# Extra TensorE matmuls in the opening of the attention phase to keep the PE clock up

A Trainium2 kernel in raw Bass, reviewed for correctness before it was run.

## The reference

~~~python
import numpy as np
import jax
import jax.numpy as jnp
def _softmax(x, axis=-1):
    return jax.nn.softmax(x, axis=axis)
def _gelu(x):
    return jax.nn.gelu(x, approximate=True)
def _silu(x):
    return jax.nn.silu(x)
def _sigmoid(x):
    return jax.nn.sigmoid(x)
def _layernorm(x, axis=-1, eps=1e-05):
    m = jnp.mean(x, axis=axis, keepdims=True)
    v = jnp.var(x, axis=axis, keepdims=True)
    return (x - m) / jnp.sqrt(v + eps)
def _scatter_add(tgt, idx, src, axis=0):
    return tgt.at[idx].add(src)
def _segment_sum(src, seg, n):
    return jax.ops.segment_sum(src, seg, n)
kernel_name = 'mk_seq_preln_d1_jaxref_r8_b267dd'
def setup_inputs(seed: int=0):
    np.random.seed(seed)
    _w = jnp.asarray
    def _L0_attn_setup():
        import jax, jax.numpy as jnp
        import numpy as np
        def _lru_forward(u, nu_log, theta_log, gamma_log, B_re, B_im, C_re, C_im, D):
            Lambda_mod = jnp.exp(-jnp.exp(nu_log))
            theta = jnp.exp(theta_log)
            Lam = Lambda_mod * jnp.cos(theta) + 1j * (Lambda_mod * jnp.sin(theta))
            gamma = jnp.exp(gamma_log)
            Bc = B_re + 1j * B_im
            Cc = C_re + 1j * C_im
            Bu = jnp.einsum('blh,nh->bln', u.astype(jnp.complex64), Bc) * gamma
            a = jnp.broadcast_to(Lam, Bu.shape)
            def combine(e1, e2):
                a1, b1 = e1
                a2, b2 = e2
                return (a1 * a2, a2 * b1 + b2)
            _, x = jax.lax.associative_scan(combine, (a, Bu), axis=1)
            y = jnp.einsum('bln,on->blo', x, Cc).real + jnp.einsum('blh,oh->blo', u, D)
            return y
        key = jax.random.key(seed)
        ks = jax.random.split(key, 9)
        Bb, L, H, N = (8, 256, 128, 64)
        rmin, rmax, max_phase = (0.0, 1.0, 6.283)
        u = jax.random.normal(ks[0], (Bb, L, H), jnp.float32)
        u1 = jax.random.uniform(ks[1], (N,), jnp.float32, 0.0001, 1.0)
        nu_log = jnp.log(-0.5 * jnp.log(u1 * (rmax + rmin) * (rmax - rmin) + rmin ** 2))
        u2 = jax.random.uniform(ks[2], (N,), jnp.float32, 0.0001, 1.0)
        theta_log = jnp.log(max_phase * u2)
        Lambda_mod = jnp.exp(-jnp.exp(nu_log))
        gamma_log = jnp.log(jnp.sqrt(1.0 - Lambda_mod ** 2))
        B_re = jax.random.normal(ks[3], (N, H), jnp.float32) / np.float32(np.sqrt(2 * H))
        B_im = jax.random.normal(ks[4], (N, H), jnp.float32) / np.float32(np.sqrt(2 * H))
        C_re = jax.random.normal(ks[5], (H, N), jnp.float32) / np.float32(np.sqrt(N))
        C_im = jax.random.normal(ks[6], (H, N), jnp.float32) / np.float32(np.sqrt(N))
        D = jax.random.normal(ks[7], (H, H), jnp.float32) / np.float32(np.sqrt(H))
        return dict(u=u, nu_log=nu_log, theta_log=theta_log, gamma_log=gamma_log, B_re=B_re, B_im=B_im, C_re=C_re, C_im=C_im, D=D)
    _L0_attn_in = _L0_attn_setup()
    def _L0_ffn_setup():
        import jax, jax.numpy as jnp
        import numpy as np
        EPS = 1e-05
        TOP_K = 2
        def _rmsnorm(x, w):
            xf = x.astype(jnp.float32)
            rms = jax.lax.rsqrt(jnp.mean(xf * xf, axis=-1, keepdims=True) + EPS)
            return (xf * rms).astype(x.dtype) * w
        def _attention(x, wq, wk, wv, wo, num_heads=16):
            B, S, H = x.shape
            D = H // num_heads
            q = (x @ wq.T).reshape(B, S, num_heads, D)
            k = (x @ wk.T).reshape(B, S, num_heads, D)
            v = (x @ wv.T).reshape(B, S, num_heads, D)
            scale = 1.0 / jnp.sqrt(jnp.float32(D)).astype(x.dtype)
            scores = jnp.einsum('bqhd,bkhd->bhqk', q, k) * scale
            probs = jax.nn.softmax(scores, axis=-1)
            out = jnp.einsum('bhqk,bkhd->bqhd', probs, v).reshape(B, S, H)
            return out @ wo.T
        def _moe(x, gate_w, w1, w2, w3):
            B, S, H = x.shape
            xf = x.reshape(-1, H)
            logits = xf @ gate_w.T
            rw, sel = jax.lax.top_k(logits, TOP_K)
            rw = jax.nn.softmax(rw.astype(jnp.float32), axis=-1).astype(x.dtype)
            E = gate_w.shape[0]
            out = jnp.zeros_like(xf)
            for e in range(E):
                we = jnp.sum(jnp.where(sel == e, rw, 0.0), axis=-1)
                h = jax.nn.silu(xf @ w1[e].T) * (xf @ w3[e].T)
                out = out + h @ w2[e].T * we[:, None]
            return out.reshape(B, S, H)
        key = jax.random.key(seed)
        ks = jax.random.split(key, 10)
        H, I, E, NH = (128, 256, 8, 16)
        B, S = (2, 256)
        s = 0.02
        return {'x': jax.random.normal(ks[0], (B, S, H), jnp.float32), 'ln1_w': jnp.ones((H,), jnp.float32), 'ln2_w': jnp.ones((H,), jnp.float32), 'wq': jax.random.normal(ks[1], (H, H), jnp.float32) * s, 'wk': jax.random.normal(ks[2], (H, H), jnp.float32) * s, 'wv': jax.random.normal(ks[3], (H, H), jnp.float32) * s, 'wo': jax.random.normal(ks[4], (H, H), jnp.float32) * s, 'gate_w': jax.random.normal(ks[5], (E, H), jnp.float32) * s, 'w1': jax.random.normal(ks[6], (E, I, H), jnp.float32) * s, 'w2': jax.random.normal(ks[7], (E, H, I), jnp.float32) * s, 'w3': jax.random.normal(ks[8], (E, I, H), jnp.float32) * s}
    _L0_ffn_in = _L0_ffn_setup()
    _d = {'L0_attn_u': _L0_attn_in['u'], 'L0_attn_nu_log': _L0_attn_in['nu_log'], 'L0_attn_theta_log': _L0_attn_in['theta_log'], 'L0_attn_gamma_log': _L0_attn_in['gamma_log'], 'L0_attn_B_re': _L0_attn_in['B_re'], 'L0_attn_B_im': _L0_attn_in['B_im'], 'L0_attn_C_re': _L0_attn_in['C_re'], 'L0_attn_C_im': _L0_attn_in['C_im'], 'L0_attn_D': _L0_attn_in['D'], 'L0_ffn_ln1_w': _L0_ffn_in['ln1_w'], 'L0_ffn_ln2_w': _L0_ffn_in['ln2_w'], 'L0_ffn_wq': _L0_ffn_in['wq'], 'L0_ffn_wk': _L0_ffn_in['wk'], 'L0_ffn_wv': _L0_ffn_in['wv'], 'L0_ffn_wo': _L0_ffn_in['wo'], 'L0_ffn_gate_w': _L0_ffn_in['gate_w'], 'L0_ffn_w1': _L0_ffn_in['w1'], 'L0_ffn_w2': _L0_ffn_in['w2'], 'L0_ffn_w3': _L0_ffn_in['w3']}
    _x0 = _d['L0_attn_u']
    _d['L0_attn_u'] = jax.random.normal(jax.random.fold_in(jax.random.key(seed), 1), (4, 1024, 128), dtype=_x0.dtype)
    del _x0
    return _d
def reference(L0_attn_u, L0_attn_nu_log, L0_attn_theta_log, L0_attn_gamma_log, L0_attn_B_re, L0_attn_B_im, L0_attn_C_re, L0_attn_C_im, L0_attn_D, L0_ffn_ln1_w, L0_ffn_ln2_w, L0_ffn_wq, L0_ffn_wk, L0_ffn_wv, L0_ffn_wo, L0_ffn_gate_w, L0_ffn_w1, L0_ffn_w2, L0_ffn_w3):
    def _L0_attn_ref(u, nu_log, theta_log, gamma_log, B_re, B_im, C_re, C_im, D):
        import jax, jax.numpy as jnp
        import numpy as np
        def _lru_forward(u, nu_log, theta_log, gamma_log, B_re, B_im, C_re, C_im, D):
            Lambda_mod = jnp.exp(-jnp.exp(nu_log))
            theta = jnp.exp(theta_log)
            Lam = Lambda_mod * jnp.cos(theta) + 1j * (Lambda_mod * jnp.sin(theta))
            gamma = jnp.exp(gamma_log)
            Bc = B_re + 1j * B_im
            Cc = C_re + 1j * C_im
            Bu = jnp.einsum('blh,nh->bln', u.astype(jnp.complex64), Bc) * gamma
            a = jnp.broadcast_to(Lam, Bu.shape)
            def combine(e1, e2):
                a1, b1 = e1
                a2, b2 = e2
                return (a1 * a2, a2 * b1 + b2)
            _, x = jax.lax.associative_scan(combine, (a, Bu), axis=1)
            y = jnp.einsum('bln,on->blo', x, Cc).real + jnp.einsum('blh,oh->blo', u, D)
            return y
        return _lru_forward(u, nu_log, theta_log, gamma_log, B_re, B_im, C_re, C_im, D)
    def _L0_ffn_ref(x, ln1_w, ln2_w, wq, wk, wv, wo, gate_w, w1, w2, w3):
        import jax, jax.numpy as jnp
        import numpy as np
        EPS = 1e-05
        TOP_K = 2
        def _rmsnorm(x, w):
            xf = x.astype(jnp.float32)
            rms = jax.lax.rsqrt(jnp.mean(xf * xf, axis=-1, keepdims=True) + EPS)
            return (xf * rms).astype(x.dtype) * w
        def _attention(x, wq, wk, wv, wo, num_heads=16):
            B, S, H = x.shape
            D = H // num_heads
            q = (x @ wq.T).reshape(B, S, num_heads, D)
            k = (x @ wk.T).reshape(B, S, num_heads, D)
            v = (x @ wv.T).reshape(B, S, num_heads, D)
            scale = 1.0 / jnp.sqrt(jnp.float32(D)).astype(x.dtype)
            scores = jnp.einsum('bqhd,bkhd->bhqk', q, k) * scale
            probs = jax.nn.softmax(scores, axis=-1)
            out = jnp.einsum('bhqk,bkhd->bqhd', probs, v).reshape(B, S, H)
            return out @ wo.T
        def _moe(x, gate_w, w1, w2, w3):
            B, S, H = x.shape
            xf = x.reshape(-1, H)
            logits = xf @ gate_w.T
            rw, sel = jax.lax.top_k(logits, TOP_K)
            rw = jax.nn.softmax(rw.astype(jnp.float32), axis=-1).astype(x.dtype)
            E = gate_w.shape[0]
            out = jnp.zeros_like(xf)
            for e in range(E):
                we = jnp.sum(jnp.where(sel == e, rw, 0.0), axis=-1)
                h = jax.nn.silu(xf @ w1[e].T) * (xf @ w3[e].T)
                out = out + h @ w2[e].T * we[:, None]
            return out.reshape(B, S, H)
        h = x + _attention(_rmsnorm(x, ln1_w), wq, wk, wv, wo)
        h = h + _moe(_rmsnorm(h, ln2_w), gate_w, w1, w2, w3)
        return h
    x = L0_attn_u
    x = x + _L0_attn_ref(_layernorm(x, axis=-1), L0_attn_nu_log, L0_attn_theta_log, L0_attn_gamma_log, L0_attn_B_re, L0_attn_B_im, L0_attn_C_re, L0_attn_C_im, L0_attn_D)
    x = x + _L0_ffn_ref(_layernorm(x, axis=-1), L0_ffn_ln1_w, L0_ffn_ln2_w, L0_ffn_wq, L0_ffn_wk, L0_ffn_wv, L0_ffn_wo, L0_ffn_gate_w, L0_ffn_w1, L0_ffn_w2, L0_ffn_w3)
    return x
_drawn_inputs = setup_inputs
def setup_inputs(seed=0):
    import zlib
    import numpy as np
    out = dict(_drawn_inputs(seed))
    spreads = {'L0_ffn_ln1_w': (1.0, 0.6), 'L0_ffn_ln2_w': (1.0, 0.6)}
    factors = {'L0_ffn_wq': 8.0,
     'L0_ffn_wk': 8.0,
     'L0_ffn_wv': 8.0,
     'L0_ffn_wo': 8.0,
     'L0_ffn_gate_w': 8.0,
     'L0_ffn_w1': 8.0,
     'L0_ffn_w2': 8.0,
     'L0_ffn_w3': 8.0}
    for name, (base, spread) in spreads.items():
        noise = np.random.default_rng([zlib.crc32(name.encode()), seed]).standard_normal(out[name].shape)
        drawn = base * np.exp(spread * noise) if base else spread * noise
        out[name] = jnp.asarray(drawn.astype(out[name].dtype))
    for name, factor in factors.items():
        out[name] = (out[name] * factor).astype(out[name].dtype)
    return out
~~~

## The kernel before

This version passed the check below.

Parts that the change does not touch are left out, as marked.

~~~python
from contextlib import ExitStack
import numpy as np
import concourse.bass as bass
from concourse import mybir
F32 = mybir.dt.float32
BF16 = mybir.dt.bfloat16
F32R = mybir.dt.float32r
I32 = mybir.dt.int32
U32 = mybir.dt.uint32
ALU = mybir.AluOpType
ACT = mybir.ActivationFunctionType
AX_X = mybir.AxisListType.X
P = 128
B, L, H = 4, 1024, 128
NS = 64
NH, HD = 16, 8
NE, INTER = 8, 256
TILES = L // P
HQ = 4
NQ = NH // HQ
QUADS = B * NQ
HALF = 512
PARTS = 2
CROSS = PARTS * PARTS * HD
ROWS = CROSS + PARTS
ODD = 64
VW = 32
BLOCKS = B * L // HALF
IC = INTER // P
EPS = 1e-5
ROUND = 1.5 * 2.0 ** 23
TWO_PI = (6.28125, 0.0019350051879882812, 3.0199159819567e-07)
# ... lines 33 to 43 left out
def build_program(nc, x, nu2, theta2, gamma_row, b_pack, b_swap, c_re_t, c_im_t, d_t, ln1, ln2,
# ... lines 45 to 47 left out
    with ctx:
        def sb(name, shape, dt=F32):
            return ctx.enter_context(nc.sbuf_tensor(name, shape, dt))
        def sem(name):
            return ctx.enter_context(nc.semaphore(name))
        q_parts = nc.dram_tensor("q_parts", [QUADS * CROSS, HQ * L], F32).ap()
        k_parts = nc.dram_tensor("k_parts", [QUADS * CROSS, HQ * L], F32).ap()
        ps = ctx.enter_context(nc.psum_tensor("ps", [P, 8, 512], F32))
        with nc.sbuf_tensor("split_parts", [P, 4, B * L], F32R) as split_parts:
# ... lines 57 to 91 left out
        qk2 = sb("qk2", [P, 2, PARTS, L], F32R)
        prob = sb("prob", [P, 8, HALF])
        qpack = sb("qpack", [P, 2, 2, HQ // 2, HALF], F32R)
        kpack = sb("kpack", [P, 2, HQ // 2, L], F32R)
        vpad = sb("vpad", [P, 2, TILES, HQ, VW])
        smax = sb("smax", [P, 2, 2, HQ // 2, 4, 2])
        nmax = sb("nmax", [P, 2, HQ // 2, 4])
        mpart = sb("mpart", [P, 2, PARTS, HQ // 2, 4])
        mtr = sb("mtr", [HQ * 4 * PARTS, P])
        oT = sb("oT", [P, HALF])
        rden = sb("rden", [P, 4 * HQ])
        logit = sb("logit", [P, 4, NE])
# ... lines 104 to 110 left out
        front = qk2[:, :, :, :].rearrange("p w a l -> p (w a l)").bitcast(F32)
        a_stage, a_T3, h_nat, h_nrm, h_T = (front[:, i * HALF:(i + 1) * HALF] for i in range(5))
        flat13 = w13[:, :, :, :].rearrange("p j e c -> p (j e c)")
        hid = prob[:, 0:4, :]
# ... lines 115 to 148 left out
        stored = sem("stored")
        def bank(i, n=1):
            return ps[:, i:i + n, :].rearrange("p a n -> p (a n)")
        block = ctx.enter_context(nc.Block())
        UNITS = 2 * TILES * HQ
        JOB = UNITS // 2
        PAIRS = UNITS // 2
        RING = 8
        START = 3
        TURN = 5
        LEAD = 24
        PACK = 16 * 6
        ROW_ITEMS = PAIRS + 2
        COL_ITEMS = UNITS + 2
        ROW_SKEW = LEAD - 1
        PV_BANK = 7
        def row_pos(g, i, opening=False):
            return ROW_SKEW + 2 * g + i + (1 if g >= 3 or opening else 0) + (1 if g >= 11 else 0)
        O_LATE, O_OWN = ROW_SKEW + 6, ROW_SKEW + 23
# ... lines 168 to 173 left out
        M_OWN, M_NEXT = col_pos(4 * (TURN + 1)) - 1, col_pos(JOB + 4 * (TURN + 1)) - 1
        LAST_ROWS = (QUADS - 1) * ROW_ITEMS
        O_LAST = LAST_ROWS + pair_pos(PAIRS - 1) + 1
        LAST_COLS = (QUADS - 1) * COL_ITEMS
# ... lines 178 to 181 left out
        AT_A, AT_O, AT_H, AT_G, AT_R = 0, 1, 8, 10, 12
        LAST_A, LAST_O, LAST_H, LAST_G, LAST_R = 8, 9, 12, 13, 15
        FIRST_BANKS, BANKS = (2, 3), (6, 7)
        FINAL_BANK = 5
        scale = float(np.float32(1.0) / np.sqrt(np.float32(HD)))
        @block.sync
        def _(sp):
# ... lines 189 to 206 left out
            def load_k(n, slot):
                for par in range(2):
                    r = par * ODD
                    sp.dma_start(
                        kpack[r:r + CROSS, slot, :, :].bitcast(F32),
                        k_parts[bass.ds(n * CROSS, CROSS), :]
                        .rearrange("r (a b l) -> r a b l", b=2, l=L)[:, :, par, :]).then_inc(pack_in[slot], 16)
            def load_q(n, slot, half):
                for par in range(2):
                    r = par * ODD
                    sp.dma_start(
                        qpack[r:r + CROSS, slot, half, :, :].bitcast(F32),
                        q_parts[bass.ds(n * CROSS, CROSS), :]
                        .rearrange("r (a b l) -> r a b l", b=2, l=L)[:, :, par, half * HALF:(half + 1) * HALF]
                    ).then_inc(pack_in[slot], 16)
            def place_maxima(slot, half):
                for par in range(2):
                    r = par * ODD + CROSS
                    sp.dma_start(
                        qpack[r:r + PARTS, slot, half, :, :].rearrange("p a q -> p (a q)").bitcast(F32),
                        mtr[16 * par:16 * par + 16, :]).then_inc(m_placed, 16)
            BATCH_PARTS = 16 * 2 * PARTS * NQ
# ... lines 229 to 258 left out
            with sp.Fori(0, BLOCKS) as t:
                sp.wait_ge(added, t * NE + (NE + 2))
                sp.dma_start(out[bass.ds(t * HALF, HALF), :].rearrange("(t p) h -> p t h", p=P),
                             xacc[:, bass.ds(t * 4, 4), :]).then_inc(stored, 16)
            sp.wait_ge(stored, 16 * BLOCKS)
        @block.gpsimd
        def _(gp):
# ... lines 266 to 271 left out
            def clear_maxima(slot):
                for par in range(2):
                    r = par * ODD + CROSS
                    gp.memset(qpack[r:r + PARTS, slot, :, :, :].bitcast(F32), 0.0).then_inc(q_clear, 1)
            gp.wait_ge(consts, 3)
            for par in range(2):
                r = par * ODD + CROSS
                gp.memset(kpack[r:r + PARTS, :, :, :].bitcast(F32), 1.0).then_inc(pads, 1)
            clear_maxima(0)
            clear_maxima(1)
# ... lines 282 to 330 left out
            def front(t):
# ... lines 332 to 341 left out
                gp.wait_ge(f_act, t * 2 + 2)
                split(h_hi[:, bass.ds(t * HALF, HALF)], h_lo[:, bass.ds(t * HALF, HALF)], h_T, t + 1, h_kept)
            gp.wait_ge(row_free, NQ * ROW_ITEMS + (O_LATE + 1))
            front(0)
# ... lines 346 to 349 left out
        def _(act):
# ... lines 351 to 373 left out
            def save_u(b):
                act.wait_ge(u_turned, b + 1)
                act.activation(u_T, bank(0, 2), ACT.Copy).then_inc(uT_saved, 1)
            def act_batch(b, has_next, first=False):
                if has_next:
                    save_u(b + 1)
                act.wait_ge(a_turned, b + 1)
                act.activation(a_T, bank(0, 2), ACT.Copy, scale=ln1c[:, 0:1]).then_inc(aT_saved, 1)
                if not first:
                    act.wait_ge(parts_out, b * (16 * 2 * PARTS * NQ))
                for w in range(2):
                    act.wait_ge(qk_done, b * 2 + (w + 1))
                    act.activation(qk2[:, w, 0, :], bank(2 + 2 * w, 2), ACT.Copy,
                                   scale=(scale, 1.0)[w]).then_inc(hi_ready, 1)
                act.wait_ge(v_done, b + 1)
# ... lines 389 to 402 left out
            def exps(v0, v1, base, units, last=False):
                for v in range(v0, v1):
                    pos = col_pos(v, last)
                    act.wait_ge(col_full, base + (pos + 1))
                    act.wait_ge(pv_done, units + (v + 1))
                    act.activation(prob[:, v % RING, :], bank(col_bank(pos)), ACT.Exp).then_inc(col_free, 1)
            def save_o(units, half):
                act.wait_ge(pv_done, units + ((half + 1) * JOB + RING))
                act.activation(oT[:, :], bank(PV_BANK), ACT.Copy).then_inc(o_saved, 1)
            def save_aT(t, banks=BANKS):
                act.wait_ge(f_pe, t * 4 + 1)
                act.activation(a_T3, bank(banks[0]), ACT.Copy).then_inc(f_act, 1)
            def save_hT(t, banks=BANKS):
                act.wait_ge(f_pe, t * 4 + 3)
                act.activation(h_T, bank(banks[0]), ACT.Copy, scale=ln2c[:, 0:1]).then_inc(f_act, 1)
            def second_weight(t):
                act.wait_ge(e2_in, t + 1)
# ... lines 420 to 451 left out
            def gates(t, has_next):
                for u in range(NE * IC):
                    act.wait_ge(up_done, t * (2 * NE * IC) + (2 * u + 1))
                    act.activation(gact[:, u % 4, :], bank(u % 2), ACT.Silu).then_inc(gate_done, 1)
                    if has_next and u == AT_A:
                        save_aT(t + 1)
# ... lines 458 to 466 left out
        def _(dve):
# ... lines 468 to 535 left out
            PER_BATCH = 19
            def states(step, b):
                dve.wait_ge(bu_done, b + 1)
                dve.tensor_tensor(bu_back, bank(2, 2), cos_t[:, :], ALU.mult)
                step(dve.tensor_tensor(state_back, bank(4, 2), sgn_sin[:, :], ALU.mult))
                dve.sem_inc(bu_read, 1)
                step(dve.tensor_tensor(bu_back, bu_back, state_back, ALU.add))
# ... lines 543 to 545 left out
            def norm_a(step, b):
                dve.wait_ge(y_done, b + 1)
                xb = xacc[:, bass.ds(b * TILES, TILES), :].rearrange("p t h -> p (t h)")
                step(dve.tensor_tensor(xb, bank(6, 2), xb, ALU.add))
                for t in range(TILES):
                    ins = dve.bn_stats(st6[:, t, :], tile(xacc, b, t))
# ... lines 552 to 564 left out
            def split_qk(b):
                for w in range(2):
                    dve.wait_ge(hi_ready, b * 2 + (w + 1))
                    dve.scalar_tensor_tensor(qk2[:, w, 1, :], bank(2 + 2 * w, 2), (scale, 1.0)[w],
                                             qk2[:, w, 0, :].bitcast(F32), ALU.mult,
                                             ALU.subtract).then_inc(lo_ready, 1)
# ... lines 571 to 578 left out
            PER_FIRST = 3
# ... lines 580 to 606 left out
            def finish_o(quad, half, full, o_bank, before):
                dve.wait_ge(row_full, full)
                o = bank(o_bank).rearrange("p (g c) -> p g c", c=VW)
                dve.reciprocal(rden[:, :], o[:, :, HD]).then_inc(dve_self, 1)
                dve.wait_ge(dve_self, before + 1)
# ... lines 612 to 614 left out
            PER_BLOCK = 22
# ... lines 616 to 618 left out
            def add_attention(step, t, banks=BANKS):
                dve.wait_ge(f_pe, t * 4 + 2)
                step(dve.tensor_tensor(four(h_nat), four(bank(banks[1])), zres[:, bass.ds(t * 4, 4), :], ALU.add))
                dve.sem_inc(h_sum, 1)
            def mean_square(step):
# ... lines 624 to 629 left out
                for k in range(4):
                    ins = dve.tensor_scalar(h_nrm[:, k * H:(k + 1) * H], h_nat[:, k * H:(k + 1) * H], r[:, k:k + 1],
                                            None, ALU.mult)
                ins.then_inc(h_ready, 1)
            def two_largest(step, t, banks=BANKS):
                dve.wait_ge(f_pe, t * 4 + 4)
                step(dve.tensor_copy(logit[:, :, :], ps[:, banks[1], 0:4 * NE].rearrange("p (t e) -> p t e", t=4)))
                dve.sem_inc(passed, 1)
                for k in range(4):
                    ins = dve.max(top[:, k, :], logit[:, k, :])
                step(ins)
                dve.sem_inc(passed, 1)
                for k in range(4):
                    ins = dve.max_index(topi[:, k, :], top[:, k, :], logit[:, k, :])
                step(ins)
                dve.tensor_tensor(wsel[:, :, 0], top[:, :, 1], top[:, :, 0], ALU.subtract).then_inc(e2_in, 1)
                step(dve.tensor_copy(topf[:, :, :], topi[:, :, 0:2]))
            def weights(step, t):
                dve.wait_ge(e2_out, t + 1)
                step(dve.tensor_scalar(wsel[:, :, 2], wsel[:, :, 1], 1.0, None, ALU.add))
                step(dve.reciprocal(wsel[:, :, 2], wsel[:, :, 2]))
                step(dve.tensor_tensor(wsel[:, :, 3], wsel[:, :, 1], wsel[:, :, 2], ALU.mult))
                for s in range(2):
                    ins = dve.tensor_tensor(eq[:, s, :, :], iota[:, :, :],
                                            topf[:, :, s:s + 1].to_broadcast([P, 4, NE]), ALU.is_equal)
                step(ins)
                for s in range(2):
                    ins = dve.tensor_tensor(eq[:, s, :, :], eq[:, s, :, :],
                                            wsel[:, :, 2 + s:3 + s].to_broadcast([P, 4, NE]), ALU.mult)
                step(ins)
                dve.tensor_tensor(route[:, bass.ds(t * 4, 4), :], eq[:, 0, :, :], eq[:, 1, :, :],
                                  ALU.add).then_inc(routed, 1)
            def first_front(before):
                count[0] = 0
                step = chain(before)
                add_attention(step, 0, FIRST_BANKS)
                mean_square(step)
                rsqrt_steps(dve, step, ms, r, tmp)
                norm_h(step)
                two_largest(step, 0, FIRST_BANKS)
                weights(step, 0)
                assert count[0] == PER_BLOCK, count[0]
            PER_QUAD = 6
            maxima(0, 16, 0, opening=True)
            split_maxima(0, 16, start)
            maxima(16, PAIRS - 2, 0, opening=True)
            start += 2
            def dve_quad(i, slot, last):
                base = i * (2 * ROW_ITEMS) + slot * ROW_ITEMS
                quad = 2 * i + slot
                own = i * (2 * PER_QUAD) + (slot * PER_QUAD + start)
                following = base + ROW_ITEMS
                maxima(PAIRS - 2, PAIRS, base)
                split_maxima(1, base + (pair_pos(PAIRS - 1) + 1), own)
                if not last:
                    maxima(0, 14, following)
                    finish_o(quad, 0, base + (O_OWN + 1), row_banks(O_OWN), own + 2)
                    maxima(14, 16, following)
                    split_maxima(0, following + (pair_pos(15) + 1), own + 3)
                    maxima(16, PAIRS - 2, following)
                    finish_o(quad, 1, following + (O_LATE + 1), row_banks(O_LATE), own + 5)
                else:
                    finish_o(quad, 0, O_LAST + 1, row_banks(O_LAST), own + 2)
                    first_front(own + 3)
                    finish_o(quad, 1, O_LAST + 2, FINAL_BANK, own + (3 + PER_BLOCK))
            with dve.Fori(0, QUADS // 2 - 1) as i:
                dve_quad(i, 0, False)
                dve_quad(i, 1, False)
            dve_quad(QUADS // 2 - 1, 0, False)
            dve_quad(QUADS // 2 - 1, 1, True)
            start += PER_QUAD * QUADS - 2
            def experts(t, has_next, first=False):
                count[0] = 0
                step = chain(t * PER_BLOCK + (start + PER_BLOCK))
                dve.wait_ge(h_acc, t + 1)
                dve.wait_ge(routed, t + 1)
                def add_expert(e):
                    row = t * 4 + (0 if e >= 0 else -4)
                    dve.wait_ge(down_done, t * NE + (e + 1))
                    dve.wait_ge(added, t * NE + (e + 2))
                    for k in range(4):
                        xt = xacc[:, bass.ds(row + k, 1), :].rearrange("p a h -> p (a h)")
                        ins = dve.scalar_tensor_tensor(
                            xt, ps[:, 4 + e % 2, k * H:(k + 1) * H],
                            route[:, bass.ds(row + k, 1), e % NE:e % NE + 1].rearrange("p a e -> p (a e)"),
                            xt, ALU.mult, ALU.add)
                    ins.then_inc(added, 1)
                for u in range(NE * IC):
                    dve.wait_ge(gate_done, t * (NE * IC) + (u + 1))
                    dve.wait_ge(up_done, t * (2 * NE * IC) + (2 * u + 2))
                    dve.tensor_tensor(hid[:, u % 4, :], bank(2 + u % 2), gact[:, u % 4, :], ALU.mult).then_inc(hid_done, 1)
                    if u % IC == 0 and (u // IC >= 2 or not first):
                        add_expert(u // IC - 2)
                    if not has_next:
                        continue
                    if u == AT_O + 1:
                        add_attention(step, t + 1)
                    if u == AT_O + 2:
                        mean_square(step)
                        rsqrt_seed(dve, step, ms, r, tmp)
                    if AT_O + 3 <= u <= AT_O + 5:
                        rsqrt_newton(dve, step, ms, r, tmp)
                    if u == AT_O + 5:
                        norm_h(step)
                    if u == AT_G + 1:
                        two_largest(step, t + 1)
                    if u == AT_R + 2:
                        weights(step, t + 1)
                if not has_next:
                    add_expert(NE - 2)
                    add_expert(NE - 1)
                assert not has_next or count[0] == PER_BLOCK, count[0]
            experts(0, True, first=True)
            with dve.Fori(1, BLOCKS - 1) as t:
                experts(t, True)
            experts(BLOCKS - 1, False)
        @block.tensor
        def _(pe):
            pe.sem_inc(pv_done, RING)
            pe.wait_ge(consts, 3)
            pe.wait_ge(w_in, 16 * 15)
            pe.wait_ge(b_scaled, 4)
            def first_half(b, first=False):
                pe.wait_ge(u_ready, b * TILES + TILES)
                for t in range(TILES):
                    ins = pe.transpose(bank(0, 2)[:, t * P:(t + 1) * P], u_nat[:, t * H:(t + 1) * H], ident[:, :])
                ins.then_inc(u_turned, 1)
                pe.wait_ge(uT_saved, b + 1)
                if not first:
                    pe.wait_ge(lo_ready, b * 2)
                for i in range(2):
                    for half in range(2):
                        ins = pe.matmul(bank(2 + 2 * i + half), wB[:, i, :], u_T[:, half * 512:(half + 1) * 512],
                                        start=True, stop=True)
                ins.then_inc(bu_done, 1)
            def product_y(b):
                pe.wait_ge(z_ready, b * 2 + 2)
                for t in range(TILES):
                    c = slice(t * P, (t + 1) * P)
                    o = bank(6, 2)[:, c]
                    for k, (lhs, rhs) in enumerate(((x_cos, wC[:, 0, :]), (x_sin, wC[:, 1, :]), (u_T, wD[:, :]))):
                        ins = pe.matmul(o, lhs[:, c], rhs, start=(k == 0 and t % 4 == 0), stop=(k == 2),
                                        skip_group_check=True)
                ins.then_inc(y_done, 1)
            def score_rows(p, slot, base, opening=False):
                pos = pair_pos(p, opening)
                half, pair, qt, kh = p // 16, p % 16 // 8, p % 8 // 2, p % 2
                first = (6 - 2 * (p % 2)) if opening and p < 16 else row_banks(pos)
                if not opening or p >= 2:
                    pe.wait_ge(row_free, base + (pos - 1))
                for par in range(2):
                    r = par * ODD
                    ins = pe.matmul(bank(first + par), qpack[r:r + ROWS, slot, half, pair, qt * P:(qt + 1) * P],
                                    kpack[r:r + ROWS, slot, pair, kh * HALF:(kh + 1) * HALF], start=True, stop=True)
                ins.then_inc(row_full, 1)
            def second_half(b, has_next):
                if has_next:
                    first_half(b + 1)
                pe.wait_ge(a_ready, b * TILES + TILES)
                for t in range(TILES):
                    ins = pe.transpose(bank(0, 2)[:, t * P:(t + 1) * P], a_nat[:, t * H:(t + 1) * H], ident[:, :])
                ins.then_inc(a_turned, 1)
                pe.wait_ge(aT_saved, b + 1)
                if has_next:
                    pe.wait_ge(bu_read, b + 2)
                for i, w in enumerate((wq, wk)):
                    for half in range(2):
                        ins = pe.matmul(bank(2 + 2 * i + half), w[:, :], a_T[:, half * 512:(half + 1) * 512],
                                        start=True, stop=True)
                    ins.then_inc(qk_done, 1)
                if has_next:
                    product_y(b + 1)
                for t in range(TILES):
                    c = slice(t * P, (t + 1) * P)
                    ins = pe.matmul(bank(0, 2)[:, c], a_T[:, c], wv[:, :], start=(t % 4 == 0), stop=True,
                                    skip_group_check=True)
                ins.then_inc(v_done, 1)
                if has_next:
                    pe.wait_ge(v_saved, b + 1)
            first_half(0, first=True)
            product_y(0)
            with pe.Fori(0, B - 1) as b:
                second_half(b, True)
            second_half(B - 1, False)
            def score_cols(v0, v1, slot, base, last):
                for v in range(v0, v1):
                    half, kt, head = v // JOB, v % JOB // HQ, v % HQ
                    pos = col_pos(v, last)
                    r = head % 2 * ODD
                    if not isinstance(base, int) or base + pos >= 3:
                        pe.wait_ge(col_free, base + (pos - 2))
                    pe.matmul(bank(col_bank(pos)), kpack[r:r + ROWS, slot, head // 2, kt * P:(kt + 1) * P],
                              qpack[r:r + ROWS, slot, half, head // 2, :],
                              start=True, stop=True).then_inc(col_full, 1)
            def weigh_values(g, slot, base, last=False):
                pe.wait_ge(col_free, base + (col_pos(4 * g + 3, last) + 1))
                for head in range(HQ):
                    v = 4 * g + head
                    kt = g % TILES
                    pe.matmul(ps[32 * head:32 * head + VW, PV_BANK, :], vpad[:, slot, kt, head, :],
                              prob[:, v % RING, :],
                              start=(kt == 0), stop=(kt == TILES - 1), skip_group_check=True).then_inc(pv_done, 1)
            def turn_maxima(job, base, pos):
                pe.wait_ge(m_split, job + 1)
                if not isinstance(base, int) or base + pos >= 3:
                    pe.wait_ge(col_free, base + (pos - 2))
                pe.transpose(ps[0:HQ * 4 * PARTS, col_bank(pos), 0:P],
                             mpart[:, :, :, :, :].rearrange("p a b c t -> p (a b c t)"),
                             ident[:, :]).then_inc(col_full, 1)
            def turn_o(job, row_item, o_bank):
                pe.wait_ge(o_saved, job + 1)
                pe.wait_ge(row_free, row_item - 1)
                for t in range(4):
                    ins = pe.transpose(ps[:, o_bank, t * P:(t + 1) * P], oT[:, t * P:(t + 1) * P], ident[:, :])
                ins.then_inc(row_full, 1)
            def turn_attention(t, banks=BANKS):
                pe.wait_ge(att_st, t * NQ + NQ)
                for k in range(4):
                    ins = pe.transpose(ps[:, banks[0], k * P:(k + 1) * P], a_stage[:, k * P:(k + 1) * P], ident[:, :])
                ins.then_inc(f_pe, 1)
            def project(t, banks=BANKS):
                pe.wait_ge(f_act, t * 2 + 1)
                for k in range(4):
                    ins = pe.matmul(ps[:, banks[1], k * H:(k + 1) * H], a_T3[:, k * P:(k + 1) * P], wo[:, :],
                                    start=(k == 0), stop=True, skip_group_check=True)
                ins.then_inc(f_pe, 1)
            def turn_h(t, banks=BANKS):
                pe.wait_ge(h_ready, t + 1)
                for k in range(4):
                    ins = pe.transpose(ps[:, banks[0], k * P:(k + 1) * P], h_nrm[:, k * P:(k + 1) * P], ident[:, :])
                ins.then_inc(f_pe, 1)
            def logits(t, banks=BANKS):
                pe.wait_ge(f_act, t * 2 + 2)
                for k in range(4):
                    ins = pe.matmul(ps[:, banks[1], k * NE:(k + 1) * NE], h_T[:, k * P:(k + 1) * P], wgate[:, :],
                                    start=(k == 0), stop=True, skip_group_check=True)
                ins.then_inc(f_pe, 1)
            def group(g, i, slot, has_next, i_next, opening=False):
                cols = i * (2 * COL_ITEMS) + slot * COL_ITEMS
                lines = i * (2 * ROW_ITEMS) + slot * ROW_ITEMS
                job = 4 * i + 2 * slot
                quad = 2 * i + slot
                if g % 8 == 0:
                    pe.wait_ge(m_placed, 32 * job + 32 * (g // 8 + 1))
                if has_next and g == 4:
                    pe.wait_ge(pack_in[1 - slot], PACK * (i_next + 1))
                    pe.wait_ge(q_clear, 2 * quad + 4)
                def rows(k):
                    if g < 4:
                        score_rows(LEAD + 2 * g + k, slot, lines, opening)
                    elif has_next:
                        score_rows(2 * g - 8 + k, 1 - slot, lines + ROW_ITEMS)
                score_cols(4 * g, 4 * g + 1, slot, cols, not has_next)
                rows(0)
                score_cols(4 * g + 1, 4 * g + 3, slot, cols, not has_next)
                rows(1)
                score_cols(4 * g + 3, 4 * g + 4, slot, cols, not has_next)
                if g == 0:
                    if not opening:
                        weigh_values(15, 1 - slot, cols - COL_ITEMS)
                else:
                    if g == 1:
                        pe.wait_ge(vpad_in, quad + 1)
                    if g % 8 == 1 and not (opening and g == 1):
                        pe.wait_ge(o_saved, job + g // 8)
                    weigh_values(g - 1, slot, cols, not has_next)
                if g == 2 and not opening:
                    turn_o(job - 1, lines + O_LATE, row_banks(O_LATE))
                if g == 10:
                    if has_next:
                        turn_o(job, lines + O_OWN, row_banks(O_OWN))
                    else:
                        turn_o(job, O_LAST, row_banks(O_LAST))
                if g == TURN:
                    turn_maxima(job + 1, cols, M_OWN)
                if g == 8 + TURN and has_next:
                    turn_maxima(job + 2, cols, M_NEXT)
                if not has_next:
                    if g == LAST_A:
                        pe.wait_ge(row_free, O_LAST)
                        turn_attention(0, FIRST_BANKS)
                    if g == LAST_O:
                        project(0, FIRST_BANKS)
                    if g == LAST_H:
                        turn_h(0, FIRST_BANKS)
                    if g == LAST_G:
                        logits(0, FIRST_BANKS)
            def pe_quad(i, slot, last=False):
                nxt = i + slot
                for g in range(START, 16):
                    group(g, i, slot, not last, nxt)
                if last:
                    weigh_values(15, slot, LAST_COLS, True)
                    turn_o(4 * i + 2 * slot + 1, O_LAST + 1, FINAL_BANK)
                else:
                    for g in range(START):
                        group(g, nxt, 1 - slot, True, nxt + (1 - slot))
            pe.wait_ge(pack_in[0], PACK)
            pe.wait_ge(q_clear, 2)
            pe.wait_ge(pads, 4)
            pe.wait_ge(lo_ready, 2 * B + 2)
            for p in range(16):
                score_rows(p, 0, 0, opening=True)
            turn_maxima(0, 0, 0)
            pe.wait_ge(v_saved, B)
            for p in range(16, LEAD):
                score_rows(p, 0, 0, opening=True)
            for g in range(START):
                group(g, 0, 0, True, 0, opening=True)
            with pe.Fori(0, QUADS // 2 - 1) as i:
                pe_quad(i, 0)
                pe_quad(i, 1)
            pe_quad(QUADS // 2 - 1, 0)
            pe_quad(QUADS // 2 - 1, 1, last=True)
            def experts(t, has_next, first=False):
                pe.wait_ge(h_kept, t + 1)
                def down(u):
                    e, c = u // IC, u % IC
                    pe.wait_ge(hid_done, t * (NE * IC) + (u + 1 + 2))
                    if c == 0:
                        pe.wait_ge(added, t * NE + (e + 1))
                    for k in range(4):
                        ins = pe.matmul(ps[:, 4 + e % 2, k * H:(k + 1) * H], hid[:, u % 4, k * P:(k + 1) * P],
                                        w2[:, e % NE, c, :], start=(c == 0 and k == 0), stop=(c == IC - 1),
                                        skip_group_check=True)
                    if c == IC - 1:
                        ins.then_inc(down_done, 1)
                for u in range(NE * IC):
                    e, c = u // IC, u % IC
                    pe.wait_ge(hid_done, t * (NE * IC) + (u + 1))
                    for j in range(2):
                        c0 = (j * NE + e) * INTER + c * P
                        for k, (w, h) in enumerate(((w13_hi, h_hi), (w13_hi, h_lo), (w13_lo, h_hi))):
                            ins = pe.matmul(bank(2 * j + u % 2), w[:, c0:c0 + P],
                                            h[:, bass.ds(t * HALF, HALF)],
                                            start=(k == 0), stop=(k == 2))
                        ins.then_inc(up_done, 1)
                    if u >= 2 or not first:
                        down(u - 2)
                    if has_next:
                        if u == AT_A:
                            turn_attention(t + 1)
                        if u == AT_O:
                            project(t + 1)
                        if u == AT_H:
                            turn_h(t + 1)
                        if u == AT_G:
                            logits(t + 1)
                if not has_next:
                    down(NE * IC - 2)
                    down(NE * IC - 1)
            pe.wait_ge(routed, 1)
            pe.wait_ge(wl_in, 16 * 3)
            pe.wait_ge(w_split, 1)
            experts(0, True, first=True)
            with pe.Fori(1, BLOCKS - 1) as t:
                experts(t, True)
            experts(BLOCKS - 1, False)
_OUT = ((B * L, H), "float32")
def kernel(**inputs):
    import concourse.bacc as _bacc
    from concourse.bass_utils import run_bass_kernel_spmd as _run
    g = {k.split("_", 1)[1].replace("attn_", "").replace("ffn_", ""): np.asarray(v) for k, v in inputs.items()}
    flat = np.ascontiguousarray
    by_quad = lambda w: flat(w.reshape(NQ, HQ, HD, H).transpose(0, 2, 1, 3).reshape(H, H).T)
    arrays = {
        "x": flat(g["u"]),
        "nu2": flat(np.concatenate([g["nu_log"]] * 2)[:, None]),
        "theta2": flat(np.concatenate([g["theta_log"]] * 2)[:, None]),
        "gamma_row": flat(np.concatenate([g["gamma_log"]] * 2)[None, :]),
        "b_pack": flat(np.concatenate([g["B_re"], g["B_im"]]).T),
        "b_swap": flat(np.concatenate([g["B_im"], g["B_re"]]).T),
        "c_re_t": flat(g["C_re"].T), "c_im_t": flat(g["C_im"].T), "d_t": flat(g["D"].T),
        "ln1": flat(g["ln1_w"][:, None]), "ln2": flat(g["ln2_w"][:, None]),
        "wq_t": by_quad(g["wq"]), "wk_t": by_quad(g["wk"]),
        "wv_t": flat(g["wv"].T), "wo_t": flat(g["wo"].T), "gate_t": flat(g["gate_w"].T),
        "w1_t": flat(g["w1"].transpose(2, 0, 1)), "w3_t": flat(g["w3"].transpose(2, 0, 1)),
        "w2_t": flat(g["w2"].reshape(NE, H, IC, P).transpose(3, 0, 2, 1)),
    }
    nc = _bacc.Bacc("TRN2", target_bir_lowering=False, num_devices=1)
    args = [nc.dram_tensor(n, a.shape, mybir.dt.from_np(a.dtype), kind="ExternalInput").ap() for n, a in arrays.items()]
    args.append(nc.dram_tensor("out", _OUT[0], mybir.dt.from_np(np.dtype(_OUT[1])), kind="ExternalOutput").ap())
    build_program(nc, *args)
    r = _run(nc, [arrays], core_ids=[0])
    return r.results[0]["out"].reshape(B, L, H)
~~~

## The change

The opening of the attention phase issues row-score pairs at the pace at which VectorE frees the row banks, so TensorE sits idle between them and its clock gate can drop. The change adds a helper, `warm_up(n)`, that issues discarded matmuls on operands already in SBUF. Four of them follow each of the eight opening pairs 16 to 23, into the PSUM bank that later holds the weighted values. That bank's first real group starts with `start=True`, so the filler results are overwritten and no semaphore count changes.

~~~diff
--- before.py
+++ after.py
@@ -781,8 +781,12 @@
                     r = par * ODD
                     ins = pe.matmul(bank(first + par), qpack[r:r + ROWS, slot, half, pair, qt * P:(qt + 1) * P],
                                     kpack[r:r + ROWS, slot, pair, kh * HALF:(kh + 1) * HALF], start=True, stop=True)
                 ins.then_inc(row_full, 1)
+            def warm_up(n):
+                for _ in range(n):
+                    pe.matmul(bank(PV_BANK), qpack[0:ROWS, 0, 0, 0, 0:P], kpack[0:ROWS, 0, 0, 0:HALF],
+                              start=True, stop=True)
             def second_half(b, has_next):
                 if has_next:
                     first_half(b + 1)
                 pe.wait_ge(a_ready, b * TILES + TILES)
@@ -933,8 +937,9 @@
             turn_maxima(0, 0, 0)
             pe.wait_ge(v_saved, B)
             for p in range(16, LEAD):
                 score_rows(p, 0, 0, opening=True)
+                warm_up(4)
             for g in range(START):
                 group(g, 0, 0, True, 0, opening=True)
             with pe.Fori(0, QUADS // 2 - 1) as i:
                 pe_quad(i, 0)
~~~

## The check

The check is the build for the chip, then a run in the instruction-level simulator with its race detector on. The run must end, and the outputs must be finite and agree with the reference within bounds. The ways it can end:

A. it passes
B. a data race: two accesses to the same memory (SBUF, PSUM or DRAM) that nothing orders, a PSUM bank conflict among them
C. a semaphore race: a wait that different increments can meet, or an increment or clear that is not ordered with a wait and can change what the wait sees
D. deadlock or hang: instructions wait on each other for ever, whether the build finds the cycle, the simulator stops, or the run times out
E. NaN or inf turns up in an output or on the way
F. wrong values: finite, but they differ from the reference by more than the check allows
G. a read of memory that was never written or still holds another tile's data, or an access out of bounds
H. the build refuses the kernel: no space, an operand or instruction that the hardware rules do not allow, or a check of the builder such as low-precision accumulation
I. the chip stops the program with an error

## The review, before the run

The change adds 8 × 4 = 32 matmuls on TensorE. They write bank 7 and read `qpack[0:ROWS, 0, 0, 0, 0:P]` and `kpack[0:ROWS, 0, 0, 0:HALF]`. They carry no wait and no increment.

**Bank 7 (`PV_BANK`), write side.** Earlier users are `product_y` in `bank(6, 2)` and opening pairs with `p < 16`, which use banks 6 and 7 when `p` is even. VectorE reads those in `maxima(0, 16, 0, opening=True)` and then runs `split_maxima(0, 16, start)`. `turn_maxima(0, 0, 0)` waits `m_split` ≥ 1 before any filler, so the readers are done. The next writer is `weigh_values(0, ...)` in group 1, on the same in-order engine. It has `start=(kt == 0)` in each of four 32-partition quadrants, which clears and overwrites. `save_o` reads only after that job's `pv_done` count. Safe. Pairs 16 to 23 take `row_banks`, whose body is not shown; groups already use those banks while bank 7 accumulates.

**Counts.** `row_full`, `col_full` and `pv_done` get no new increments, so no wait shifts. No deadlock or semaphore race is added.

**Build rules.** Dtype (F32R), 34 partitions from partition 0, 128 stationary columns and 512 output columns all match `score_rows`. One bank is written.

**`kpack` slot 0, read side.** Its ones rows are covered by `pads` ≥ 4 and its data by `pack_in[0]` ≥ `PACK`. The slot is reloaded only for a later quad. Safe.

**`qpack` slot 0, half 0, read side.** `ROWS = CROSS + PARTS = 34`, so the filler reads partitions 0 to 33. Rows 0 to 31 are the q parts. Rows 32 and 33 are the maxima rows, zeroed by `clear_maxima(0)` and covered by `q_clear` ≥ 2.

They have a second writer. `place_maxima(slot, half)` has sync DMA `mtr` into `qpack[r:r + PARTS, slot, half, :, :]`, with `r = par * ODD + CROSS`. For parity 0, slot 0, half 0 this is partitions 32 and 33, both pairs, all 512 columns. The filler reads the same partitions at pair 0, columns 0 to 127, which is 2 × 128 elements in common.

**When that DMA runs.** Its source is the transposed maxima from `turn_maxima(0, 0, 0)`, issued before the opening pairs 16 to 23. Its completion is required by group 0: `if g % 8 == 0: pe.wait_ge(m_placed, 32 * job + 32 * (g // 8 + 1))`, which is 32 for job 0. So the write lies between the transpose and group 0, exactly where the fillers are.

**What could order the two.**
- Filler after DMA: TensorE would need a wait on `m_placed` or something behind it. The waits there are `v_saved` ≥ `B` and `row_free`. VectorE's `maxima(16, PAIRS - 2, ...)` frees rows with no visible dependence on `m_placed`.
- DMA after filler: an increment issued after the filler would have to reach sync. After the last `warm_up(4)`, TensorE's next action is the `m_placed` wait itself, with no increment in between. No hidden wait on sync can cover those last four matmuls.

The old code was safe because pairs 0 to 15 read half 0 before the transpose, and pairs 16 to 23 read half 1 (`half = p // 16`). The filler indexes half 0 in the one window where that half is being rewritten.

The windows also overlap in time. By the Trainium skill's DMA page a transfer has a fixed cost near 2 µs. The window holds 8 × (2 + 4) = 48 matmuls of 512 columns, roughly 10 µs even at about 216 ns each.

**Values.** The raced rows feed only discarded results, and both old and new contents are finite, so neither wrong numbers nor NaN should follow. The race detector judges accesses, not whether the result is used.

Least trusted place: the filler's `qpack` operand, rows 32 and 33 of half 0, against `place_maxima(0, 0)`. Reading half 1, only rows `0:CROSS`, or another stable operand would avoid it.

Chances: A 6%, B 89%, C 1%, D 1%, E 0.5%, F 0.5%, G 1%, H 1%, I 0%.

Forecast: B

## The result

The version failed with a data race.

~~~text
RaceCondition: Single-core race (core 0)
WRITE(qpack) without proper synchronization with prior op READ(qpack) which is PE instruction #269, but this WRITE is only synchronized with PE instructions through #257. The current op is SDMA packets on HWDGE queue of SP (qSPDynamicHW) engines 0,1 (#83 on engine 0).
Prior Instruction I-6543 :  PE Matmult out=[dt.float32@ps_set+3584:[[4096, 128], [1, 512]]] in=[dt.float32r@kpack_set:[[4096, 34], [1, 512]], dt.float32r@qpack_set:[[4096, 34], [1, 128]]] start_tensor_calc=True stop_tensor_calc=True tile_size=(64, 128) tile_position=(0, 0) 
Current Instruction I-272 :  SP DMACopy wait:S[col_free]>=1 out=[dt.float32@qpack_set+131072:[[4096, 2], [128, 8], [1, 128]]] in=[dt.float32@mtr_set:[[128, 16], [1, 1], [1, 128]]] queue=qSPDynamicHW mode=Copy oob_is_err=True cce_op=AluOpType.bypass single_packet=False ant_dge_precooked=False  update:S[m_placed]+=16
~~~

## The repair

A later version passed the same check. Against the failing version:

~~~diff
--- before.py
+++ after.py
@@ -778,19 +778,19 @@
                 if not opening or p >= 2:
                     pe.wait_ge(row_free, base + (pos - 1))
                 for par in range(2):
                     r = par * ODD
                     ins = pe.matmul(bank(first + par), qpack[r:r + ROWS, slot, half, pair, qt * P:(qt + 1) * P],
                                     kpack[r:r + ROWS, slot, pair, kh * HALF:(kh + 1) * HALF], start=True, stop=True)
                 ins.then_inc(row_full, 1)
             def warm_up(n):
                 for _ in range(n):
-                    pe.matmul(bank(PV_BANK), qpack[0:ROWS, 0, 0, 0, 0:P], kpack[0:ROWS, 0, 0, 0:HALF],
+                    pe.matmul(bank(PV_BANK), qpack[0:CROSS, 0, 0, 0, 0:P], kpack[0:CROSS, 0, 0, 0:HALF],
                               start=True, stop=True)
             def second_half(b, has_next):
                 if has_next:
                     first_half(b + 1)
                 pe.wait_ge(a_ready, b * TILES + TILES)
                 for t in range(TILES):
                     ins = pe.transpose(bank(0, 2)[:, t * P:(t + 1) * P], a_nat[:, t * H:(t + 1) * H], ident[:, :])
                 ins.then_inc(a_turned, 1)
                 pe.wait_ge(aT_saved, b + 1)
~~~

## Why

**The fault.** `warm_up` reads `qpack[0:ROWS, 0, 0, 0, 0:P]`. `ROWS = CROSS + PARTS` is 32 + 2 = 34, so each filler matmul reads partitions 0 to 33 of slot 0, half 0, pair 0, columns 0 to 127. Partitions 32 and 33 are the maxima rows. `place_maxima` writes them by DMA at `r = par * ODD + CROSS`, which is 32 for parity 0.

**The message, decoded.** `qpack` holds 2 × 2 × 2 × 512 = 4096 elements per partition.
- The write starts at offset 131072 = 32 × 4096, which is partition 32, slot 0, half 0. Its pattern covers 2 partitions of 8 × 128 = 1024 elements, both pairs of that half. The source is 16 rows from the start of `mtr`. This is `place_maxima` for parity 0, slot 0, half 0.
- The read is a matmul into `ps` at 3584 = 7 × 512, which is `PV_BANK`. It takes 34 partitions by 128 columns of `qpack` from offset 0 and 34 by 512 of `kpack`. This is a `warm_up` matmul.
- The overlap is partitions 32 and 33, columns 0 to 127. The parity 1 DMA writes partitions 96 and 97, which the filler does not read.

**The order of events.** TensorE issues `turn_maxima(0, 0, 0)`, which fills the first column bank. The DMA's only printed wait is `col_free` ≥ 1, which stands for the release of that bank. The wait therefore orders the DMA after the transpose and after TensorE's earlier work.

TensorE then runs pairs 16 to 23, each followed by `warm_up(4)`. The fillers have no increment that sync waits for before this write. Nor does TensorE wait on `m_placed` until group 0. The detector states this directly: the write is synchronized through PE #257, and the read is #269.

The earlier version had no such read. Pairs 0 to 15 use half 0 but precede the transpose. Pairs 16 to 23 use `half = p // 16` = 1, and group 0 waits on `m_placed` before half 0 is used again.

**The repair.** `qpack[0:CROSS, ...]` removes the race. The filler now reads partitions 0 to 31, and the DMA writes 32 and 33. The two no longer share a byte, so this cures the race without relying on timing or on a hidden wait.

The change to `kpack[0:CROSS, ...]` removes no conflict, because the maxima DMA does not write `kpack`. It keeps the two operands at the same contraction length of 32. Bank 7, the count of fillers and their place in the program are unchanged, and that version passed. The output bank was therefore not the cause, and no increment on the fillers was needed once the overlap was gone.

**Not settled.** Nothing shown measures whether the fillers keep the clock up, with 34 rows or with 32. The failing run is shown only by its race report, so its output values were not seen.

## On a chip

Probably only the checker objects, though no chip run is shown: the raced rows feed results in bank 7 that no one reads before the first `weigh_values` of each quadrant overwrites them with `start=(kt == 0)`, which per the Trainium skill's PSUM page clears the bits and overwrites. The read also cannot change what the DMA stores, so either order leaves the same `qpack`. The same slice in a matmul whose result is used would give values that depend on timing.

## The review in hindsight

The review named both sides of the race and the overlap of 2 × 128 elements, and the message shows exactly these. The deciding step was to split the 34 rows by writer. Rows 0 to 31 come from `load_q`, but rows 32 and 33 have "a second writer", and that writer runs between the transpose and group 0.

The argument about ordering was also sound without the sync lines. After the last `warm_up(4)`, TensorE goes straight to the `m_placed` wait with no increment, so no hidden wait of sync could cover those matmuls.

One direction was closed less firmly. That VectorE's `maxima(16, PAIRS - 2, ...)` has "no visible dependence on `m_placed`" rested on lines left out. The message shows only that the detector found no order between the two accesses.

Bank 7 and the counts were called safe, and the repaired version kept both and passed.

## What to carry to other kernels

A matmul whose result is thrown away still reads its operands, and each read needs an order against every writer of those bytes. When filler work borrows an existing buffer, list the writers row by row and check which of them can run in the window where the filler stands, since a slice copied from a real user may be safe only in that user's place. A narrower slice that leaves out the rows being rewritten removes the conflict with that writer without any new semaphore; the rows that stay still have to be checked against their own writers.
